# A change to a kernel

A Trainium2 kernel in raw Bass. Each change is traced through the code before it is run; then its result is given, and at the end why.

## The inputs

The reference program's inputs, by name, type and shape:

~~~text
x: float32 [6250, 64]
src: int32 [200000]
dst: int32 [200000]
edge_attr_64: float32 [200000, 64]
edge_weight: float32 [200000]
L0_gnn_weights: float32 [5]
L0_gnn_Wgcn: float32 [64, 64]
L0_gnn_bgcn: float32 [64]
L0_gnn_Wsage_s: float32 [64, 64]
L0_gnn_Wsage_n: float32 [64, 64]
L0_gnn_bsage: float32 [64]
L0_gnn_gin_eps: float32 []
L0_gnn_Wgin: float32 [64, 64]
L0_gnn_bgin: float32 [64]
L0_gnn_Wgc1: float32 [64, 64]
L0_gnn_Wgc2: float32 [64, 64]
L0_gnn_bgc: float32 [64]
L0_gnn_Wedge: float32 [64, 64]
L0_gnn_bedge: float32 [64]
~~~

## The kernel

This version passes the check below. Lines that stand in the diff are not repeated here, as marked.

~~~python
from contextlib import ExitStack
import concourse.bass as bass
import numpy as np
from concourse import mybir
F32 = mybir.dt.float32
BF16 = mybir.dt.bfloat16
I32 = mybir.dt.int32
U32 = mybir.dt.uint32
ALU = mybir.AluOpType
ACT = mybir.ActivationFunctionType
AX = mybir.AxisListType
P = 128
N, D = 6250, 64
E = 200000
TILES = 8
# ... lines 16 to 25 stand in the diff
SUMS = NPAD + WINDOW
TROW = D + 4
BLOCK = 3 * D + TROW
DEG_CHUNKS = 2
FAR = 1.0e6
EPS = 1e-5
GROUP = 7
assert CHUNKS == STEPS * UNROLL and NT % GROUP == 0 and UNROLL == 2 * DEG_CHUNKS
def build(nc, x, src, dst, edge_attr, edge_weight, mix, Wgcn, bgcn, Wsage_s, Wsage_n, bsage,
          gin_eps, Wgin, bgin, Wgc1, Wgc2, bgc, Wedge, bedge, out):
    ctx = ExitStack()
    with ctx:
        def sb(name, shape, dt=F32):
            return ctx.enter_context(nc.sbuf_tensor(name, shape, dt))
        def pb(name, shape):
            return ctx.enter_context(nc.psum_tensor(name, shape, F32))
        def sem(name):
            return ctx.enter_context(nc.semaphore(name))
        table = nc.dram_tensor("node_table", [NPAD, TROW], F32, kind="Internal").ap()
        LOW, HIGH = P, CHUNKS - P
        groups = ((0, P), (1, HIGH))
# ... lines 47 to 59 stand in the diff
        unfit_any = sb("unfit_any", [P, 1])
        fits = sb("fits", [P, 1])
        base = sb("base", [P, 2])
        base_row = sb("base_row", [1, CHUNKS], I32)
        passes = sb("passes", [1, 1], I32)
        e_src = sb("e_src", [P, CHUNKS, TILES], U32)
        e_dst = sb("e_dst", [P, CHUNKS, TILES])
        e_win = sb("e_win", [P, CHUNKS, TILES], BF16)
        e_tmp = sb("e_tmp", [P, CHUNKS, TILES])
        e_w = sb("e_w", [P, CHUNKS, TILES])
        w_parts = sb("w_parts", [P, CHUNKS, TILES, 4], BF16)
# ... lines 71 to 81 stand in the diff
        inv_root = sb("inv_root", [P, NT])
        inv_count = sb("inv_count", [P, NT])
        table_sb = sb("table_sb", [P, NT, TROW])
        idx = sb("idx", [P, UNROLL, TILES], U32)
        wroot = sb("wroot", [P, UNROLL, TILES])
        sums = sb("sums", [P, 2, SUMS])
        xT = area[0:D + 1, :]
        W_in = sb("W_in", [P, 7, D])
        b_in = sb("b_in", [D + 1, 5, D])
        mix_sb = sb("mix_sb", [P, 5])
        eps_sb = sb("eps_sb", [P, 1])
# ... lines 93 to 111 stand in the diff
        dve_chain, pass_step = sem("dve_chain"), sem("pass_step")
        pool_chain = sem("pool_chain")
# ... lines 114 to 125 stand in the diff
        wroot_ready, summed_in = sem("wroot_ready"), sem("summed_in")
        feat_ready = sem("feat_ready")
        chunk_product = sem("chunk_product")
        added = sem("added")
        weights_mixed = sem("weights_mixed")
        out_product, out_taken = sem("out_product"), sem("out_taken")
        centred, squared, var_ready, root_ready = sem("centred"), sem("squared"), sem("var_ready"), sem("root_ready")
        out_ready, stored = sem("out_ready"), sem("stored")
        FLIPS = 3 * 2 * (TILES // 4)
# ... lines 135 to 153 stand in the diff
            cut = full - full % 16
            v = t[0:full * NT, :].rearrange("(p t) d -> p t d", t=NT)
            rest = N - full * NT
            return ((v[0:cut], rows[0:cut]), (v[cut:full], rows[cut:full]),
                    (t[full * NT:N, :].rearrange("(p t) d -> p t d", p=1), rows[full:full + 1, 0:rest]))
# ... lines 159 to 167 stand in the diff
                sp.dma_start(to, of).then_inc(x_loaded, 16)
            sp.wait_ge(table_ready, 1)
            sp.dma_start(table.rearrange("(p t) d -> p (t d)", p=P),
                         table_sb[:, :, :].rearrange("p t d -> p (t d)")).then_inc(table_stored, 16)
            sp.wait_ge(base_stored, 1)
            n_pass = sp.value_load(passes[0:1, 0:1], min_val=1, max_val=WINDOWS)
            with sp.Fori(0, n_pass) as v:
                with sp.Fori(0, STEPS) as i:
                    for u in range(UNROLL):
                        c = i * UNROLL + u
                        start = c * CHUNK
                        if u == UNROLL - 1:
                            start = nc.s_assert_within(start - (c // (CHUNKS - 1)) * ((CHUNKS - 1) * CHUNK - LAST_START),
                                                       min_val=0, max_val=LAST_START,
                                                       skip_runtime_bounds_check_because="the last chunk is moved back")
                        sp.wait_ge(feat_ready, v * CHUNKS + c + 1)
# ... lines 184 to 210 stand in the diff
            with pool.Fori(0, n_pass) as v:
                with pool.Fori(0, STEPS) as i:
                    for u in range(UNROLL):
                        it = v * CHUNKS + i * UNROLL + u
                        pool.wait_ge(staged, it + 1)
                        pool.wait_ge(chunk_product, it + 1)
                        pool.sem_inc(gathers_begun, 1)
                        for j in range(TILES):
                            nc.gpsimd.indirect_dma_start(
                                out=feat[:, u, j, 3 * D:BLOCK], out_offset=None, in_=table,
                                in_offset=bass.IndirectOffsetOnAxis(ap=idx[:, u, j:j + 1], axis=0),
# ... lines 222 to 228 stand in the diff
                    act.dma_start(W_in[half * D:(half + 1) * D, k, :], W).then_inc(small_loaded, 16)
            for k, b in enumerate((bgcn, bsage, bgin, bgc, bedge)):
# ... lines 231 to 236 stand in the diff
            with act.Fori(0, n_pass) as v:
                with act.Fori(0, STEPS) as i:
                    for s in range(2):
                        step = v * 2 * STEPS + i * 2 + s
                        act.wait_ge(deg_product, step + 1)
                        nc.scalar.copy(w_stage[:, s], w_parts[:, bass.ds(i * UNROLL + s * DEG_CHUNKS, DEG_CHUNKS)]
                                       ).then_inc(w_staged, 1)
            act.wait_ge(root_in, 1)
            nc.scalar.activation(deg_root[:], deg_max[:, :, 0], ACT.Sqrt).then_inc(root_out, 1)
            for q in range(XFLIPS):
# ... lines 247 to 264 stand in the diff
            def link(ins):
# ... lines 266 to 287 stand in the diff
            dve.wait_ge(unfit_counted, 1)
# ... lines 289 to 315 stand in the diff
            dve.wait_ge(w_split, 1)
            n_pass = dve.value_load(passes[0:1, 0:1], min_val=1, max_val=WINDOWS)
            def window(v, count):
                nc.vector.tensor_scalar(e_tmp[:], e_dst[:], win_off[:, 0:1], -1.0, ALU.subtract, ALU.max).then_inc(pass_step, 1)
                dve.wait_ge(pass_step, count + v * 3 + 1)
                nc.vector.tensor_scalar(e_win[:], e_tmp[:], float(WINDOW), None, ALU.min).then_inc(pass_step, 1)
# ... lines 322 to 348 stand in the diff
            dve.wait_ge(deg_nodes, 1)
            nc.vector.tensor_scalar(deg_max[:], misc_ps[:, 0:2 * NT].rearrange("p (t k) -> p t k", k=2), 1.0, None,
                                    ALU.max).then_inc(root_in, 1)
            dve.wait_ge(root_in, 1)
            link(nc.vector.reciprocal(inv_count[:], deg_max[:, :, 1]))
            dve.wait_ge(root_out, 1)
            link(nc.vector.reciprocal(inv_root[:], deg_root[:]))
            dve.wait_ge(x_loaded, X_LOADED)
            nc.vector.tensor_copy(table_sb[:, :, D:D + 1], inv_root[:, :].unsqueeze(2)).then_inc(table_ready, 1)
            dve.wait_ge(small_loaded, 16 * 21)
            GCN, SAGE_S, SAGE_N, GIN, GC1, GC2, EDGE = range(7)
            lo, hi = slice(0, D), slice(D, P)
            def scaled(to, of, by):
                return nc.vector.tensor_scalar(to, of, by, None, ALU.mult)
# ... lines 363 to 375 stand in the diff
            link(plus(W_node[D:D + 1], b_in[D:D + 1, 2], mix_sb[D:D + 1, 2:3]))
            nc.vector.tensor_tensor(out=W_node[lo], in0=W_node[lo], in1=ident[lo, 0:D], op=ALU.add)
            link(plus(W_node[D:D + 1], b_in[D:D + 1, 3], mix_sb[D:D + 1, 3:4]))
            link(plus(W_node[D:D + 1], b_in[D:D + 1, 4], mix_sb[D:D + 1, 4:5]))
            dve.sem_inc(weights_mixed, 1)
            link(nc.vector.memset(win_off[:], 0.0))
# ... lines 382 to 387 stand in the diff
                        turn = v * STEPS + i + 1
                        w = e_w[:, c].unsqueeze(2).to_broadcast([P, TILES, D])
                        dve.wait_ge(chunk_product, it + 1)
                        nc.vector.tensor_tensor(
                            out=hot[:, u], in0=e_win[:, c].unsqueeze(2).to_broadcast([P, TILES, WINDOW]),
                            in1=iota_b[:, :].unsqueeze(1).to_broadcast([P, TILES, WINDOW]), op=ALU.is_equal)
                        dve.wait_ge(gathered[u], turn * (16 * TILES))
                        xs = feat[:, u, :, 3 * D:4 * D]
                        nc.vector.tensor_tensor(out=wroot[:, u], in0=e_w[:, c], in1=feat[:, u, :, 4 * D],
                                                op=ALU.mult).then_inc(wroot_ready, 1)
                        dve.wait_ge(attr_loaded[u], turn * 16)
                        nc.vector.tensor_tensor(out=attr[:, u], in0=attr[:, u], in1=xs, op=ALU.add).then_inc(summed_in, 1)
                        nc.vector.tensor_tensor(out=feat[:, u, :, 2 * D:3 * D], in0=xs, in1=w, op=ALU.mult)
                        dve.wait_ge(wroot_ready, it + 1)
                        nc.vector.tensor_tensor(out=feat[:, u, :, D:2 * D], in0=xs,
                                                in1=wroot[:, u].unsqueeze(2).to_broadcast([P, TILES, D]), op=ALU.mult)
                        dve.wait_ge(summed_in, it + 1)
                        nc.vector.scalar_tensor_tensor(out=feat[:, u, :, 0:D], in0=attr[:, u], scalar=0.0, in1=w,
                                                       op0=ALU.max, op1=ALU.mult).then_inc(feat_ready, 1)
# ... lines 407 to 414 stand in the diff
                            "p (k n) -> p k n", k=2), op=ALU.add).then_inc(added, 1)
                    for u in range(UNROLL):
                        features(u)
# ... lines 418 to 452 stand in the diff
            for g, n in groups:
                last = nc.tensor.transpose(misc_ps[0:1, P + g * P:P + g * P + n], base[0:n, g:g + 1], ident[0:n, 0:n])
            last.then_inc(base_flipped, 1)
            q = 0
            for k, rows in enumerate((row_dst, row_w, row_src)):
                if k == 1:
                    pe.wait_ge(w_loaded, ROWS_LOADED)
# ... lines 460 to 466 stand in the diff
                            pe.wait_ge(flip_used, q - 2)
                        for j in range(4):
                            last = nc.tensor.transpose(flip_ps[(q - 1) % 2][:, j * P:j * P + n],
                                                       v[0:n, 4 * half + j], ident[0:n, 0:n])
                        last.then_inc(flipped, 1)
            pe.wait_ge(base_stored, 1)
            n_pass = pe.value_load(passes[0:1, 0:1], min_val=1, max_val=WINDOWS)
            pe.sem_inc(deg_product, 2)
            with pe.Fori(0, n_pass) as v:
                with pe.Fori(0, STEPS) as i:
                    for s in range(2):
                        step = v * 2 * STEPS + i * 2 + s
                        pe.wait_ge(hot_b_ready, step + 1)
                        pe.wait_ge(w_staged, step + 1)
                        pe.wait_ge(deg_added, step * DEG_CHUNKS + 1)
# ... lines 482 to 488 stand in the diff
                last = nc.tensor.matmul(misc_ps[:, 2 * t:2 * t + 2], deg_sum[:, t:t + (P - 1) * NT + 1:NT], part_sel[:, :],
                                        start=True, stop=True)
            last.then_inc(deg_nodes, 1)
            pe.wait_ge(x_loaded, X_LOADED)
            pe.wait_ge(flip_used, FLIPS)
            for q in range(XFLIPS):
                if q >= 2:
                    pe.wait_ge(x_flip_used, q - 1)
# ... lines 497 to 502 stand in the diff
                        it = v * CHUNKS + i * UNROLL + u
                        pe.wait_ge(feat_ready, it + 1 + UNROLL)
                        pe.wait_ge(added, it + 1)
                        for k in range(2):
                            for j in range(TILES):
                                last = nc.tensor.matmul(acc_ps[u % 2][:, k * WINDOW:(k + 1) * WINDOW],
                                                        feat[:, u, j, 2 * D * k:2 * D * (k + 1)], hot[:, u, j],
# ... lines 510 to 528 stand in the diff
          "L0_gnn_Wgc1", "L0_gnn_Wgc2", "L0_gnn_bgc", "L0_gnn_Wedge", "L0_gnn_bedge")
def kernel(**inputs):
    import concourse.bacc as bacc
    from concourse.bass_utils import run_bass_kernel_spmd
    nc = bacc.Bacc("TRN2", target_bir_lowering=False, num_devices=1)
    arrays, args = {}, []
    for name in INPUTS:
        a = np.ascontiguousarray(inputs[name])
        if a.ndim == 0 or name.endswith("gin_eps"):
            a = a.reshape(1, 1)
        arrays[f"in_{name}"] = a
        args.append(nc.dram_tensor(f"in_{name}", a.shape, mybir.dt.from_np(a.dtype), kind="ExternalInput").ap())
    out = nc.dram_tensor("out", (N, D), F32, kind="ExternalOutput").ap()
    build(nc, *args, out)
    return run_bass_kernel_spmd(nc, [arrays], core_ids=[0]).results[0]["out"]
~~~

## The check

Each version is built for the chip and then run in the instruction-level simulator with its race detector on. The run must end, and the outputs must be finite and agree with the reference within bounds. A version can fail by a data race, a semaphore race, a deadlock, NaN or inf, wrong values, a read of memory that it has not written, or a refusal by the build. The simulator fills memory that was never written with NaN and refuses most reads of bytes that still belong to an earlier tile.

## Change 1, to the kernel above

~~~diff
--- before.py
+++ after.py
@@ -16,10 +16,10 @@
 CHUNK = P * TILES
 CHUNKS = -(-E // CHUNK)
 LAST_START = E - CHUNK
-LAST_NEW = E - (CHUNKS - 1) * CHUNK
+LAST_OLD = (CHUNKS - 1) * CHUNK - LAST_START
 UNROLL = 4
 STEPS = CHUNKS // UNROLL
-WINDOW = 64
+WINDOW = 48
 WINDOWS = -(-N // WINDOW)
 NT = -(-N // P)
 NPAD = P * NT
@@ -47,13 +47,14 @@
         area = sb("area", [P, NPAD])
         raw_src, raw_dst = (area[:, k * 2 * CHUNK:(k + 1) * 2 * CHUNK].bitcast(I32).rearrange("p (g e) -> p g e", g=2)
                             for k in range(2))
+        row_src = area[:, 0:2 * CHUNK].rearrange("p (g e) -> p g e", g=2)
         row_w = area[:, 4 * CHUNK:6 * CHUNK].rearrange("p (g e) -> p g e", g=2)
         attr = sb("attr", [P, UNROLL, TILES, D])
         feat = sb("feat", [P, UNROLL, TILES, BLOCK])
         attr_flat, feat_flat = (t[:, :, :, :].rearrange("p u j b -> p (u j b)") for t in (attr, feat))
-        row_src, row_real = attr_flat[:, 0:CHUNK], attr_flat[:, CHUNK:2 * CHUNK]
         hot = sb("hot", [P, UNROLL, TILES, WINDOW])
-        row_dst = hot[:, :, :, :].rearrange("p u j n -> p (u j n)").rearrange("p (g e) -> p g e", g=2)
+        row_far = hot[:, :, :, :].rearrange("p u j n -> p (u j n)")[:, 0:CHUNK]
+        row_dst = attr_flat[:, 0:2 * CHUNK].rearrange("p (g e) -> p g e", g=2)
         least = sb("least", [P, 2])
         most = sb("most", [P, 2])
         unfit = sb("unfit", [P, 2])
@@ -71,11 +72,12 @@
         ident = sb("ident", [P, P])
         ones = sb("ones", [P, P])
         iota_b = sb("iota_b", [P, WINDOW], BF16)
+        iota_t = sb("iota_t", [P, WINDOW, DEG_CHUNKS * TILES], BF16)
         win_off = sb("win_off", [P, 1])
         part_sel = sb("part_sel", [4, 2])
         part_ones = sb("part_ones", [4, 2])
         w_stage = sb("w_stage", [P, 2, DEG_CHUNKS, TILES, 4], BF16)
-        hot_b = sb("hot_b", [P, 2, DEG_CHUNKS * TILES, WINDOW], BF16)
+        hot_b = sb("hot_b", [P, 2, WINDOW, DEG_CHUNKS * TILES], BF16)
         deg_sum = feat_flat[0:4, 0:SUMS]
         deg_max = sb("deg_max", [P, NT, 2])
         deg_root = sb("deg_root", [P, NT])
@@ -93,19 +95,19 @@
         eps_ln = sb("eps_ln", [P, 1])
         gin_scale = sb("gin_scale", [P, 1])
         W_node = sb("W_node", [D + 1, D])
-        W_low = sb("W_low", [P, 2, D])
-        W_high = sb("W_high", [P, 2, D])
+        W_pair = sb("W_pair", [P, 2, 2, D])
+        h_node = sb("h_node", [P, NT, D])
         h = feat_flat[:, 0:NT * D].rearrange("p (t d) -> p t d", d=D)
-        h_tmp = feat_flat[:, NT * D:(NT + 2 * GROUP) * D].rearrange("p (k t d) -> p k t d", k=2, d=D)
-        squares = attr_flat[:, 0:GROUP * D].rearrange("p (t d) -> p t d", d=D)
+        h_tmp = feat_flat[:, NT * D:(NT + 4 * GROUP) * D].rearrange("p (k t d) -> p k t d", k=4, d=D)
+        squares = attr_flat[:, 0:2 * GROUP * D].rearrange("p (s t d) -> p s t d", s=2, d=D)
         mean = sb("mean", [P, NT])
         var = sb("var", [P, NT])
-        acc_ps = [pb(f"acc_ps{i}", [P, 512]) for i in range(2)]
-        flip_ps = [pb(f"flip_ps{i}", [P, 512]) for i in range(2)]
-        misc_ps = pb("misc_ps", [P, 512])
-        node_ps, gcn_ps, sage_ps = (pb(n, [P, 512]) for n in ("node_ps", "gcn_ps", "sage_ps"))
+        psum = pb("psum", [P, 8 * 512])
+        bank = [psum[:, k * 512:(k + 1) * 512] for k in range(8)]
+        acc_ps, flip_ps, misc_ps, node_ps = bank[0:2], bank[2:4], bank[4], bank[5:7]
+        pair_ps = psum[:, :].rearrange("p (s k t c) -> p s k t c", s=2, k=2, c=2 * D)
         dst_loaded, src_loaded, w_loaded = sem("dst_loaded"), sem("src_loaded"), sem("w_loaded")
-        pad_dst, pad_src, pad_w, pad_x = (sem(f"pad_{n}") for n in ("dst", "src", "w", "x"))
+        far_ready, pad_x, zeroed = sem("far_ready"), sem("pad_x"), sem("zeroed")
         x_loaded, small_loaded = sem("x_loaded"), sem("small_loaded")
         consts = sem("consts")
         gathers_begun, windows_set = sem("gathers_begun"), sem("windows_set")
@@ -114,12 +116,13 @@
         unfit_ready, unfit_counted = sem("unfit_ready"), sem("unfit_counted")
         base_ready, base_flipped, base_stored = sem("base_ready"), sem("base_flipped"), sem("base_stored")
         rows_ready, flipped, flip_used = sem("rows_ready"), sem("flipped"), sem("flip_used")
-        w_split = sem("w_split")
+        w_high, w_split = sem("w_high"), sem("w_split")
         w_staged = sem("w_staged")
         hot_b_ready, deg_product, deg_added = sem("hot_b_ready"), sem("deg_product"), sem("deg_added")
         deg_nodes, root_in, root_out = sem("deg_nodes"), sem("root_in"), sem("root_out")
         table_ready, table_stored = sem("table_ready"), sem("table_stored")
         x_flipped, x_flip_used = sem("x_flipped"), sem("x_flip_used")
+        node_product, node_taken = sem("node_product"), sem("node_taken")
         staged = sem("staged")
         gathered = [sem(f"gathered{u}") for u in range(UNROLL)]
         attr_loaded = [sem(f"attr_loaded{u}") for u in range(UNROLL)]
@@ -135,19 +138,29 @@
         XFLIPS = -(-NT // 4)
         GROUPS = NT // GROUP
         block = ctx.enter_context(nc.Block())
+        flat_w, flat_tmp = (t[:, :, :].rearrange("p c j -> p (c j)") for t in (e_w, e_tmp))
+        parts = w_parts[:, :, :, :].rearrange("p c j k -> p (c j) k")
+        def flip_place(t, g, n, half):
+            return t[:, g * P:g * P + n, 4 * half:4 * half + 4].rearrange("p c j -> p j c")
+        def flip_of(q, n):
+            return flip_ps[(q - 1) % 2].rearrange("p (j c) -> p j c", j=4)[:, :, 0:n]
+        def first_windows(eng, i):
+            return nc.values_load_multi_w_load_instructions(
+                base_row[0:1, bass.ds(i * UNROLL, UNROLL)], engines=(eng.engine,), min_val=0, max_val=N - 1,
+                skip_runtime_bounds_check_because="destinations are nodes")[1]
         def window_at(first, v):
             return nc.s_assert_within(first + v * WINDOW, 0, NPAD,
                                       skip_runtime_bounds_check_because="first is 0 in all passes but the first")
         def rows_of(t, c0, c1):
             return t[c0 * CHUNK:c1 * CHUNK].rearrange("(c e) -> c e", e=CHUNK)
-        FULL = CHUNKS - 1 - P
-        FULL16 = FULL - FULL % 16
         def load_rows(eng, t, rows, loaded):
             eng.dma_start(rows[:, 0, :], rows_of(t, 0, P)).then_inc(loaded, 16)
-            eng.dma_start(rows[0:FULL16, 1, :], rows_of(t, P, P + FULL16)).then_inc(loaded, 16)
-            eng.dma_start(rows[FULL16:FULL, 1, :], rows_of(t, P + FULL16, P + FULL)).then_inc(loaded, 16)
-            eng.dma_start(rows[FULL:FULL + 1, 1, CHUNK - LAST_NEW:],
-                          t[E - LAST_NEW:E].rearrange("(a e) -> a e", a=1)).then_inc(loaded, 16)
+            full = CHUNKS - 1 - P
+            cut = full - full % 16
+            eng.dma_start(rows[0:cut, 1, :], rows_of(t, P, P + cut)).then_inc(loaded, 16)
+            eng.dma_start(rows[cut:full, 1, :], rows_of(t, P + cut, P + full)).then_inc(loaded, 16)
+            eng.dma_start(rows[full:full + 1, 1, :],
+                          t[LAST_START:E].rearrange("(a e) -> a e", a=1)).then_inc(loaded, 16)
         ROWS_LOADED = 4 * 16
         def node_rows(t, rows):
             full = N // NT
@@ -159,9 +172,7 @@
         X_LOADED = 3 * 16
         @block.sync
         def _(sp):
-            sp.wait_ge(pad_dst, 1)
             load_rows(sp, dst, raw_dst, dst_loaded)
-            sp.wait_ge(pad_src, 1)
             load_rows(sp, src, raw_src, src_loaded)
             sp.wait_ge(pad_x, 1)
             for of, to in node_rows(x, table_sb[:, :, 0:D]):
@@ -184,27 +195,47 @@
                         sp.dma_start(attr[:, u, :, :].rearrange("p j d -> p (j d)"),
                                      edge_attr[bass.ds(start, CHUNK), :].rearrange(
                                          "(p j) d -> p (j d)", p=P)).then_inc(attr_loaded[u], 16)
-            sp.wait_ge(out_ready, GROUPS)
-            for to, of in node_rows(out, h):
-                sp.dma_start(to, of).then_inc(stored, 16)
-            sp.wait_ge(stored, X_LOADED)
+            full, rest = N // NT, N % NT
+            cut, n_out = full - full % 16, 0
+            of_full = out[0:full * NT, :].rearrange("(p t) d -> p t d", t=NT)
+            of_last = out[full * NT:N, :].rearrange("(p t) d -> p t d", p=1)
+            for g in range(GROUPS):
+                sp.wait_ge(out_ready, g + 1)
+                t0, t1 = g * GROUP, (g + 1) * GROUP
+                for p0, p1 in ((0, cut), (cut, full)):
+                    sp.dma_start(of_full[p0:p1, t0:t1], h[p0:p1, t0:t1]).then_inc(stored, 16)
+                    n_out += 1
+                if t0 < rest:
+                    sp.dma_start(of_last[:, t0:min(t1, rest)], h[full:full + 1, t0:min(t1, rest)]).then_inc(stored, 16)
+                    n_out += 1
+            sp.wait_ge(stored, 16 * n_out)
         @block.gpsimd
         def _(pool):
-            nc.gpsimd.memset(raw_dst[:, 1, :], int(FAR)).then_inc(pad_dst, 1)
-            nc.gpsimd.memset(raw_src[:, 1, :], 0).then_inc(pad_src, 1)
+            nc.gpsimd.memset(table_sb[:], 0.0).then_inc(pad_x, 1)
+            nc.gpsimd.memset(row_far[:], 0.0).then_inc(pool_chain, 1)
+            pool.wait_ge(pool_chain, 1)
+            nc.gpsimd.affine_select(out=row_far[:, 0:LAST_OLD], in_=row_far[:, 0:LAST_OLD], compare_op=ALU.not_equal,
+                                    fill=FAR, base=-(HIGH - 1), pattern=[[0, LAST_OLD]],
+                                    channel_multiplier=1).then_inc(far_ready, 1)
             nc.gpsimd.iota(iota_b[:], [[1, WINDOW]], base=0, channel_multiplier=0,
+                           allow_small_or_imprecise_dtypes=True).then_inc(consts, 1)
+            nc.gpsimd.iota(iota_t[:], [[1, WINDOW], [0, DEG_CHUNKS * TILES]], base=0, channel_multiplier=0,
                            allow_small_or_imprecise_dtypes=True).then_inc(consts, 1)
             nc.gpsimd.memset(ident[:], 0.0).then_inc(pool_chain, 1)
             nc.gpsimd.memset(ones[:], 1.0).then_inc(consts, 1)
-            pool.wait_ge(pool_chain, 1)
+            pool.wait_ge(pool_chain, 2)
             nc.gpsimd.affine_select(out=ident[:], in_=ident[:], compare_op=ALU.not_equal, fill=1.0, base=0,
                                     pattern=[[-1, P]], channel_multiplier=1).then_inc(consts, 1)
             nc.gpsimd.memset(part_ones[:], 1.0).then_inc(pool_chain, 1)
-            pool.wait_ge(pool_chain, 2)
+            pool.wait_ge(pool_chain, 3)
             nc.gpsimd.affine_select(out=part_sel[:, 0:1], in_=part_ones[:, 0:1], compare_op=ALU.is_ge, fill=0.0,
                                     base=2, pattern=[[0, 1]], channel_multiplier=-1).then_inc(consts, 1)
             nc.gpsimd.affine_select(out=part_sel[:, 1:2], in_=part_ones[:, 1:2], compare_op=ALU.is_ge, fill=0.0,
                                     base=-3, pattern=[[0, 1]], channel_multiplier=1).then_inc(consts, 1)
+            nc.gpsimd.memset(w_parts[:, :, :, 3:4], 1.0).then_inc(zeroed, 1)
+            nc.gpsimd.memset(deg_sum[:], 0.0).then_inc(zeroed, 1)
+            nc.gpsimd.memset(sums[:], 0.0).then_inc(zeroed, 1)
+            nc.gpsimd.memset(W_pair[:], 0.0).then_inc(zeroed, 1)
             pool.wait_ge(table_stored, 16)
             pool.wait_ge(base_stored, 1)
             n_pass = pool.value_load(passes[0:1, 0:1], min_val=1, max_val=WINDOWS)
@@ -222,7 +253,6 @@
                             ).then_inc(gathered[u], 16)
         @block.scalar
         def _(act):
-            act.wait_ge(pad_w, 1)
             load_rows(act, edge_weight, row_w, w_loaded)
             for k, W in enumerate((Wgcn, Wsage_s, Wsage_n, Wgin, Wgc1, Wgc2, Wedge)):
                 for half in range(2):
@@ -231,6 +261,21 @@
                 act.dma_start(b_in[D:D + 1, k, :], b.rearrange("(a d) -> a d", a=1)).then_inc(small_loaded, 16)
             act.dma_start(mix_sb[:, :], mix.rearrange("(a k) -> a k", a=1).to_broadcast([P, 5])).then_inc(small_loaded, 16)
             act.dma_start(eps_sb[:, :], gin_eps.to_broadcast([P, 1])).then_inc(small_loaded, 16)
+            q = FLIPS // 3
+            for to in (e_w, e_src):
+                if to is e_src:
+                    act.wait_ge(src_loaded, ROWS_LOADED)
+                    for g, n in groups:
+                        nc.scalar.copy(row_src[0:n, g], raw_src[0:n, g]).then_inc(rows_ready, 1)
+                for g, n in groups:
+                    for half in range(TILES // 4):
+                        q += 1
+                        act.wait_ge(flipped, q)
+                        nc.scalar.copy(flip_place(to, g, n, half), flip_of(q, n)).then_inc(flip_used, 1)
+                if to is e_w:
+                    act.wait_ge(flip_used, q)
+                    nc.scalar.copy(parts[:, :, 0], flat_w).then_inc(w_high, 1)
+            act.wait_ge(flip_used, FLIPS)
             act.wait_ge(base_stored, 1)
             n_pass = act.value_load(passes[0:1, 0:1], min_val=1, max_val=WINDOWS)
             act.wait_ge(w_split, 1)
@@ -247,18 +292,22 @@
                 n = min(4, NT - 4 * q) * P
                 act.wait_ge(x_flipped, q + 1)
                 nc.scalar.copy(xT[0:D, 4 * P * q:4 * P * q + n], flip_ps[q % 2][0:D, 0:n]).then_inc(x_flip_used, 1)
+            for g in range(GROUPS):
+                act.wait_ge(node_product, g + 1)
+                nc.scalar.copy(h_node[:, g * GROUP:(g + 1) * GROUP],
+                               node_ps[g % 2][:, 0:GROUP * D].rearrange("p (t d) -> p t d", d=D)).then_inc(node_taken, 1)
             with act.Fori(0, n_pass) as v:
                 with act.Fori(0, STEPS) as i:
                     for u in range(UNROLL):
                         act.wait_ge(feat_ready, v * CHUNKS + i * UNROLL + u + 1)
                         nc.scalar.copy(idx[:, u], e_src[:, i * UNROLL + u]).then_inc(staged, 1)
             for g in range(GROUPS):
+                tiles = slice(g * GROUP, (g + 1) * GROUP)
                 act.wait_ge(centred, g + 1)
-                if g:
-                    act.wait_ge(var_ready, g)
-                nc.scalar.activation(squares[:], h[:, g * GROUP:(g + 1) * GROUP], ACT.Square).then_inc(squared, 1)
-            act.wait_ge(var_ready, GROUPS)
-            nc.scalar.activation(deg_root[:], var[:], ACT.Sqrt, bias=eps_ln[:], scale=1.0 / D).then_inc(root_ready, 1)
+                nc.scalar.activation(squares[:, g % 2], h[:, tiles], ACT.Square).then_inc(squared, 1)
+                act.wait_ge(var_ready, g + 1)
+                nc.scalar.activation(deg_root[:, tiles], var[:, tiles], ACT.Sqrt, bias=eps_ln[:], scale=1.0 / D
+                                     ).then_inc(root_ready, 1)
         @block.vector
         def _(dve):
             chain = [0]
@@ -266,22 +315,17 @@
                 chain[0] += 1
                 ins.then_inc(dve_chain, 1)
                 dve.wait_ge(dve_chain, chain[0])
-            nc.vector.memset(row_w[:, 1, :], 0.0).then_inc(pad_w, 1)
             dve.sem_inc(deg_added, DEG_CHUNKS + 1)
             dve.sem_inc(added, 2)
             dve.sem_inc(feat_ready, UNROLL)
-            nc.vector.memset(table_sb[:], 0.0).then_inc(pad_x, 1)
-            nc.vector.memset(deg_sum[:], 0.0)
-            nc.vector.memset(sums[:], 0.0)
             nc.vector.memset(eps_ln[:], EPS)
-            link(nc.vector.memset(w_parts[:], 1.0))
+            nc.vector.memset(least[:], 0.0)
+            link(nc.vector.memset(most[:], 0.0))
             dve.wait_ge(dst_loaded, ROWS_LOADED)
-            for g in range(2):
-                link(nc.vector.tensor_copy(row_dst[:, g], raw_dst[:, g]))
-                nc.vector.tensor_reduce(out=least[:, g:g + 1], in_=row_dst[:, g], axis=AX.X, op=ALU.min)
-                link(nc.vector.scalar_tensor_tensor(out=row_real[:], in0=row_dst[:, g], scalar=float(N), in1=row_dst[:, g],
-                                                    op0=ALU.is_lt, op1=ALU.mult))
-                link(nc.vector.tensor_reduce(out=most[:, g:g + 1], in_=row_real[:], axis=AX.X, op=ALU.max))
+            for g, n in groups:
+                nc.vector.tensor_reduce(out=least[0:n, g:g + 1], in_=raw_dst[0:n, g], axis=AX.X, op=ALU.min)
+                last = nc.vector.tensor_reduce(out=most[0:n, g:g + 1], in_=raw_dst[0:n, g], axis=AX.X, op=ALU.max)
+            link(last)
             link(nc.vector.tensor_tensor(out=unfit[:], in0=most[:], in1=least[:], op=ALU.subtract))
             link(nc.vector.tensor_scalar(unfit[:], unfit[:], WINDOW - 0.5, None, ALU.is_gt))
             nc.vector.tensor_reduce(out=unfit_any[:], in_=unfit[:], axis=AX.X, op=ALU.max).then_inc(unfit_ready, 1)
@@ -289,27 +333,19 @@
             link(nc.vector.tensor_scalar(fits[:], misc_ps[:, 0:1], 0.5, None, ALU.is_lt))
             nc.vector.tensor_scalar(passes[:], fits[0:1, :], 1.0 - WINDOWS, float(WINDOWS), ALU.mult, ALU.add)
             link(nc.vector.tensor_scalar(base[:], least[:], fits[:, 0:1], None, ALU.mult))
-            for g, n in groups:
-                last = nc.vector.tensor_scalar(row_dst[0:n, g], row_dst[0:n, g], base[0:n, g:g + 1], None, ALU.subtract)
-            last.then_inc(base_ready, 1)
+            nc.vector.tensor_scalar(row_dst[:, 0], raw_dst[:, 0], base[:, 0:1], None, ALU.subtract)
+            dve.wait_ge(far_ready, 1)
+            nc.vector.scalar_tensor_tensor(out=row_dst[0:HIGH, 1], in0=raw_dst[0:HIGH, 1], scalar=base[0:HIGH, 1:2],
+                                           in1=row_far[0:HIGH], op0=ALU.subtract, op1=ALU.add).then_inc(base_ready, 1)
             dve.wait_ge(base_flipped, 1)
             nc.vector.tensor_copy(base_row[:], misc_ps[0:1, P:P + CHUNKS]).then_inc(base_stored, 1)
-            dve.wait_ge(src_loaded, ROWS_LOADED)
             q = 0
-            for k, to in enumerate((e_dst, e_w, e_src)):
-                for g, n in groups:
-                    if k == 2:
-                        nc.vector.tensor_copy(row_src[0:n], raw_src[0:n, g]).then_inc(rows_ready, 1)
-                    for half in range(TILES // 4):
-                        q += 1
-                        dve.wait_ge(flipped, q)
-                        nc.vector.tensor_copy(
-                            to[:, g * P:g * P + n, 4 * half:4 * half + 4].rearrange("p c j -> p j c"),
-                            flip_ps[(q - 1) % 2][:, :].rearrange("p (j c) -> p j c", j=4)[:, :, 0:n]).then_inc(flip_used, 1)
-            dve.wait_ge(flip_used, FLIPS)
-            flat_w, flat_tmp = (t[:, :, :].rearrange("p c j -> p (c j)") for t in (e_w, e_tmp))
-            parts = w_parts[:, :, :, :].rearrange("p c j k -> p (c j) k")
-            link(nc.vector.tensor_copy(parts[:, :, 0], flat_w))
+            for g, n in groups:
+                for half in range(TILES // 4):
+                    q += 1
+                    dve.wait_ge(flipped, q)
+                    nc.vector.tensor_copy(flip_place(e_dst, g, n, half), flip_of(q, n)).then_inc(flip_used, 1)
+            dve.wait_ge(w_high, 1)
             link(nc.vector.tensor_tensor(out=flat_tmp, in0=flat_w, in1=parts[:, :, 0], op=ALU.subtract))
             link(nc.vector.tensor_copy(parts[:, :, 1], flat_tmp))
             nc.vector.tensor_tensor(out=parts[:, :, 2], in0=flat_tmp, in1=parts[:, :, 1], op=ALU.subtract).then_inc(w_split, 1)
@@ -322,27 +358,27 @@
                 nc.vector.tensor_scalar(win_off[:], win_off[:], float(WINDOW), None, ALU.add).then_inc(pass_step, 1)
                 dve.wait_ge(pass_step, count + v * 3 + 3)
                 dve.sem_inc(windows_set, 1)
-            dve.wait_ge(consts, 5)
+            dve.wait_ge(consts, 6)
             link(nc.vector.memset(win_off[:], 0.0))
+            dve.wait_ge(zeroed, 4)
             with dve.Fori(0, n_pass) as v:
                 window(v, 0)
                 with dve.Fori(0, STEPS) as i:
+                    firsts = first_windows(dve, i)
                     for s in range(2):
                         step = v * 2 * STEPS + i * 2 + s
                         dve.wait_ge(deg_product, step + 1)
                         tiles = e_win[:, bass.ds(i * UNROLL + s * DEG_CHUNKS, DEG_CHUNKS)].rearrange("p c j -> p (c j)")
                         nc.vector.tensor_tensor(
-                            out=hot_b[:, s], in0=tiles.unsqueeze(2).to_broadcast([P, DEG_CHUNKS * TILES, WINDOW]),
-                            in1=iota_b[:, :].unsqueeze(1).to_broadcast([P, DEG_CHUNKS * TILES, WINDOW]),
-                            op=ALU.is_equal).then_inc(hot_b_ready, 1)
+                            out=hot_b[:, s], in0=tiles.unsqueeze(1).to_broadcast([P, WINDOW, DEG_CHUNKS * TILES]),
+                            in1=iota_t[:, :, :], op=ALU.is_equal).then_inc(hot_b_ready, 1)
                     for s in range(2):
                         step = v * 2 * STEPS + i * 2 + s
                         dve.wait_ge(deg_product, step + 3)
                         for k in range(DEG_CHUNKS):
-                            c = i * UNROLL + s * DEG_CHUNKS + k
-                            at = dve.value_load(base_row[0:1, bass.ds(c, 1)], min_val=0, max_val=N - 1)
-                            to = deg_sum[:, bass.ds(window_at(at, v), WINDOW)]
-                            dve.wait_ge(deg_added, v * CHUNKS + c + DEG_CHUNKS + 1)
+                            u = s * DEG_CHUNKS + k
+                            to = deg_sum[:, bass.ds(window_at(firsts[u], v), WINDOW)]
+                            dve.wait_ge(deg_added, v * CHUNKS + i * UNROLL + u + DEG_CHUNKS + 1)
                             nc.vector.tensor_tensor(out=to, in0=to, in1=acc_ps[s][0:4, k * WINDOW:(k + 1) * WINDOW],
                                                     op=ALU.add).then_inc(deg_added, 1)
             link(nc.vector.memset(xT[D:D + 1, :], 1.0))
@@ -363,13 +399,13 @@
             def plus(to, of, by):
                 return nc.vector.scalar_tensor_tensor(out=to, in0=of, scalar=by, in1=to, op0=ALU.mult, op1=ALU.add)
             link(nc.vector.tensor_scalar(gin_scale[:], eps_sb[:], 1.0, mix_sb[:, 2:3], ALU.add, ALU.mult))
-            scaled(W_low[lo, 0], W_in[lo, EDGE], mix_sb[lo, 4:5])
-            scaled(W_high[hi, 0], W_in[hi, GCN], mix_sb[hi, 0:1])
-            scaled(W_high[hi, 1], W_in[hi, SAGE_N], mix_sb[hi, 1:2])
-            scaled(W_low[lo, 1], W_in[lo, GIN], mix_sb[lo, 2:3])
+            scaled(W_pair[lo, 0, 0], W_in[lo, EDGE], mix_sb[lo, 4:5])
+            scaled(W_pair[hi, 0, 1], W_in[hi, GCN], mix_sb[hi, 0:1])
+            scaled(W_pair[hi, 1, 1], W_in[hi, SAGE_N], mix_sb[hi, 1:2])
+            scaled(W_pair[lo, 1, 0], W_in[lo, GIN], mix_sb[lo, 2:3])
             nc.vector.tensor_scalar(W_node[lo], W_in[lo, SAGE_S], mix_sb[lo, 1:2], None, ALU.mult)
             link(scaled(W_node[D:D + 1], b_in[D:D + 1, 0], mix_sb[D:D + 1, 0:1]))
-            plus(W_low[lo, 1], W_in[lo, GC2], mix_sb[lo, 3:4])
+            plus(W_pair[lo, 1, 0], W_in[lo, GC2], mix_sb[lo, 3:4])
             plus(W_node[lo], W_in[lo, GIN], gin_scale[lo])
             link(plus(W_node[D:D + 1], b_in[D:D + 1, 1], mix_sb[D:D + 1, 1:2]))
             plus(W_node[lo], W_in[lo, GC1], mix_sb[lo, 3:4])
@@ -382,6 +418,7 @@
             with dve.Fori(0, n_pass) as v:
                 window(v, n_pass * 3)
                 with dve.Fori(0, STEPS) as i:
+                    firsts = first_windows(dve, i)
                     def features(u):
                         c = i * UNROLL + u
                         it = v * CHUNKS + c
@@ -407,8 +444,7 @@
                     def add(u):
                         c = i * UNROLL + u
                         it = v * CHUNKS + c
-                        at = dve.value_load(base_row[0:1, bass.ds(c, 1)], min_val=0, max_val=N - 1)
-                        to = sums[:, :, bass.ds(window_at(at, v), WINDOW)]
+                        to = sums[:, :, bass.ds(window_at(firsts[u], v), WINDOW)]
                         dve.wait_ge(chunk_product, it + 1 + UNROLL)
                         dve.wait_ge(added, it + 2)
                         nc.vector.tensor_tensor(out=to, in0=to, in1=acc_ps[u % 2][:, 0:2 * WINDOW].rearrange(
@@ -418,35 +454,32 @@
                         if u:
                             add(u - 1)
                     add(UNROLL - 1)
+            def per_node(t, tiles):
+                return t[:, tiles].unsqueeze(2).to_broadcast([P, GROUP, D])
             for g in range(GROUPS):
-                tiles = slice(g * GROUP, (g + 1) * GROUP)
-                cols = GROUP * D
-                def per_node(t):
-                    return t[:, tiles].unsqueeze(2).to_broadcast([P, GROUP, D])
-                def ps(t):
-                    return t[:, 0:cols].rearrange("p (t d) -> p t d", d=D)
+                tiles, s = slice(g * GROUP, (g + 1) * GROUP), g % 2
+                relu_gcn, wx_sage = (pair_ps[:, s, k, 0:GROUP] for k in range(2))
+                t0, t1 = h_tmp[:, 2 * s], h_tmp[:, 2 * s + 1]
                 dve.wait_ge(out_product, g + 1)
-                nc.vector.tensor_tensor(out=h_tmp[:, 0], in0=ps(gcn_ps), in1=per_node(inv_root), op=ALU.mult)
-                link(nc.vector.tensor_tensor(out=h_tmp[:, 1], in0=ps(sage_ps), in1=per_node(inv_count), op=ALU.mult))
-                link(nc.vector.tensor_tensor(out=h_tmp[:, 0], in0=h_tmp[:, 0], in1=h_tmp[:, 1], op=ALU.add))
-                nc.vector.tensor_tensor(out=h[:, tiles], in0=ps(node_ps), in1=h_tmp[:, 0], op=ALU.add).then_inc(out_taken, 1)
+                nc.vector.tensor_tensor(out=t0, in0=relu_gcn[:, :, D:2 * D], in1=per_node(inv_root, tiles), op=ALU.mult)
+                nc.vector.tensor_tensor(out=t1, in0=wx_sage[:, :, D:2 * D], in1=per_node(inv_count, tiles), op=ALU.mult)
+                link(nc.vector.tensor_tensor(out=h[:, tiles], in0=relu_gcn[:, :, 0:D], in1=h_node[:, tiles], op=ALU.add))
+                link(nc.vector.tensor_tensor(out=t0, in0=t0, in1=t1, op=ALU.add))
+                nc.vector.tensor_tensor(out=h[:, tiles], in0=wx_sage[:, :, 0:D], in1=h[:, tiles], op=ALU.add).then_inc(out_taken, 1)
                 dve.wait_ge(out_taken, g + 1)
+                link(nc.vector.tensor_tensor(out=h[:, tiles], in0=h[:, tiles], in1=t0, op=ALU.add))
                 link(nc.vector.tensor_reduce(out=mean[:, tiles], in_=h[:, tiles], axis=AX.X, op=ALU.add))
                 link(nc.vector.tensor_scalar(mean[:, tiles], mean[:, tiles], 1.0 / D, None, ALU.mult))
-                nc.vector.tensor_tensor(out=h[:, tiles], in0=h[:, tiles], in1=per_node(mean), op=ALU.subtract).then_inc(centred, 1)
+                nc.vector.tensor_tensor(out=h[:, tiles], in0=h[:, tiles], in1=per_node(mean, tiles), op=ALU.subtract).then_inc(centred, 1)
                 dve.wait_ge(squared, g + 1)
-                nc.vector.tensor_reduce(out=var[:, tiles], in_=squares[:], axis=AX.X, op=ALU.add).then_inc(var_ready, 1)
-            dve.wait_ge(root_ready, 1)
-            link(nc.vector.reciprocal(var[:], deg_root[:]))
-            for g in range(GROUPS):
-                tiles = slice(g * GROUP, (g + 1) * GROUP)
-                nc.vector.tensor_tensor(out=h[:, tiles], in0=h[:, tiles],
-                                        in1=var[:, tiles].unsqueeze(2).to_broadcast([P, GROUP, D]),
-                                        op=ALU.mult).then_inc(out_ready, 1)
+                nc.vector.tensor_reduce(out=var[:, tiles], in_=squares[:, s], axis=AX.X, op=ALU.add).then_inc(var_ready, 1)
+                dve.wait_ge(root_ready, g + 1)
+                link(nc.vector.reciprocal(var[:, tiles], deg_root[:, tiles]))
+                nc.vector.tensor_tensor(out=h[:, tiles], in0=h[:, tiles], in1=per_node(var, tiles), op=ALU.mult).then_inc(out_ready, 1)
         @block.tensor
         def _(pe):
             pe.sem_inc(chunk_product, UNROLL)
-            pe.wait_ge(consts, 5)
+            pe.wait_ge(consts, 6)
             pe.wait_ge(unfit_ready, 1)
             nc.tensor.matmul(misc_ps[:, 0:1], ones[:], unfit_any[:], start=True, stop=True).then_inc(unfit_counted, 1)
             pe.wait_ge(base_ready, 1)
@@ -460,7 +493,7 @@
                 for g, n in groups:
                     if k == 2:
                         pe.wait_ge(rows_ready, g + 1)
-                    v = (rows[:, g] if k < 2 else rows[:, :]).rearrange("c (p j) -> c j p", j=TILES)
+                    v = rows[:, g].rearrange("c (p j) -> c j p", j=TILES)
                     for half in range(TILES // 4):
                         q += 1
                         if q > 2:
@@ -482,7 +515,7 @@
                         for k in range(DEG_CHUNKS):
                             for j in range(TILES):
                                 last = nc.tensor.matmul(acc_ps[s][0:4, k * WINDOW:(k + 1) * WINDOW], w_stage[:, s, k, j],
-                                                        hot_b[:, s, k * TILES + j], start=(j == 0), stop=(j == TILES - 1))
+                                                        hot_b[:, s, :, k * TILES + j], start=(j == 0), stop=(j == TILES - 1))
                         last.then_inc(deg_product, 1)
             pe.wait_ge(deg_added, n_pass * CHUNKS + DEG_CHUNKS + 1)
             for t in range(NT):
@@ -497,6 +530,16 @@
                 for t in range(4 * q, min(4 * q + 4, NT)):
                     last = nc.tensor.transpose(flip_ps[q % 2][0:D, (t % 4) * P:(t % 4 + 1) * P], table_sb[:, t, 0:D], ident[:])
                 last.then_inc(x_flipped, 1)
+            pe.wait_ge(weights_mixed, 1)
+            pe.wait_ge(x_flip_used, XFLIPS)
+            for g in range(GROUPS):
+                if g >= 2:
+                    pe.wait_ge(node_taken, g - 1)
+                for n in range(GROUP):
+                    t = g * GROUP + n
+                    last = nc.tensor.matmul(node_ps[g % 2][:, n * D:(n + 1) * D], xT[:, t * P:(t + 1) * P], W_node[:, :],
+                                            start=True, stop=True)
+                last.then_inc(node_product, 1)
             with pe.Fori(0, n_pass) as v:
                 with pe.Fori(0, STEPS) as i:
                     for u in range(UNROLL):
@@ -510,19 +553,15 @@
                                                         start=(j == 0), stop=(j == TILES - 1))
                         last.then_inc(chunk_product, 1)
             pe.wait_ge(added, n_pass * CHUNKS + 2)
-            pe.wait_ge(weights_mixed, 1)
-            pe.wait_ge(x_flip_used, XFLIPS)
+            pe.wait_ge(node_taken, GROUPS)
             for g in range(GROUPS):
-                if g:
-                    pe.wait_ge(out_taken, g)
-                for n in range(GROUP):
-                    t, to = g * GROUP + n, slice(n * D, (n + 1) * D)
-                    nodes = slice(t, t + (P - 1) * NT + 1, NT)
-                    nc.tensor.matmul(node_ps[:, to], sums[0:D, 0, nodes], W_low[0:D, 0], start=True, stop=False)
-                    nc.tensor.matmul(node_ps[:, to], sums[0:D, 1, nodes], W_low[0:D, 1], start=False, stop=False)
-                    nc.tensor.matmul(node_ps[:, to], xT[:, t * P:(t + 1) * P], W_node[:, :], start=False, stop=True)
-                    nc.tensor.matmul(gcn_ps[:, to], sums[D:P, 0, nodes], W_high[D:P, 0], start=True, stop=True)
-                    last = nc.tensor.matmul(sage_ps[:, to], sums[D:P, 1, nodes], W_high[D:P, 1], start=True, stop=True)
+                if g >= 2:
+                    pe.wait_ge(out_taken, g - 1)
+                for k in range(2):
+                    for n in range(GROUP):
+                        t = g * GROUP + n
+                        last = nc.tensor.matmul(pair_ps[:, g % 2, k, n], sums[:, k, t:t + (P - 1) * NT + 1:NT],
+                                                W_pair[:, k].rearrange("p a d -> p (a d)"), start=True, stop=True)
                 last.then_inc(out_product, 1)
 INPUTS = ("x", "src", "dst", "edge_attr_64", "edge_weight", "L0_gnn_weights", "L0_gnn_Wgcn", "L0_gnn_bgcn",
           "L0_gnn_Wsage_s", "L0_gnn_Wsage_n", "L0_gnn_bsage", "L0_gnn_gin_eps", "L0_gnn_Wgin", "L0_gnn_bgin",
~~~

### Trace

1. The hunks, in order.
- Constants: `LAST_OLD` = 195·1024 − 198976 = 704; `WINDOW` 64 to 48; so `SUMS` = 6272 + 48 = 6320 and `WINDOWS` = 131.
- Views: `row_src` moves onto `raw_src`'s bytes in `area`; `row_dst` moves to `attr_flat`; `row_far` lies in `hot`.
- Tiles: `iota_t`, a transposed `hot_b`, `W_pair`, `h_node`; one 16 KiB `psum` cut into banks, with `pair_ps` over all of it.
- Semaphores: `far_ready`, `zeroed`, `w_high`, `node_product`, `node_taken` added; three pads removed.
- Loads: the last chunk is loaded whole; pad waits go. Stores go out per group.
- Pool: takes the memsets of `table_sb`, `w_parts`, `deg_sum`, `sums`, `W_pair`.
- ACT: takes the flips of `e_w` and `e_src`, the high weight part, the node copies and a square root per group.
- DVE: minima from `raw_dst`, the `e_dst` flips only, new epilogue.
- PE: strided `hot_b`, early node matmuls, paired output matmuls.

2. Window and last chunk. `affine_select` fills FAR at partition 67, columns 0:704, which are the edges chunk 194 already has. `scalar_tensor_tensor` adds it, so those destinations clamp to 48 and match none of iota 0..47; 48 is exact in bf16. An unfit chunk leads to 131 passes, the last offset being 130·48 = 6240, inside 6320. Rows 68..127 of group 1 are never read, because reductions, copies and transposes use `0:n`, and `least`/`most` are cleared first. `row_far` is 1024 of the 1536 floats in `hot`, and DVE waits `far_ready`. This closes.

3. `row_src` over `raw_src`. ACT cannot overwrite destinations here: `raw_dst` is the next 2·`CHUNK` columns of `area`. Even so, ACT writes `row_src` after `act.wait_ge(flipped, 8)`; PE's flips follow its `base_ready` wait, and that increment sits on DVE's last read of `raw_dst`. Ordered.

4. Space. In bytes per partition the large tiles are: area 25088, attr 8192, feat 33280, hot 6144, four edge tables 25088, e_win 3136, w_parts 12544, hot_b 3072, iota_t 1536, table_sb 13328, sums 50560, h_node 12544, and W_in with b_in 3072. The small ones bring the sum near 203000. The Trainium skill's SBUF page leaves about 208 KiB, 212992 bytes, so over 9 KiB stays free.

5. PSUM and the epilogue. `pair_ps[:, s, k]` is 1024 floats, two banks; slots t 0..3 lie in one and 4..6 in the next, so no matmul crosses a bank. s=0 uses banks 0-3 and s=1 banks 4-7. Does g=0 or 1 hit acc, flip, misc or node data still in use? PE first waits `added` for all chunks and `node_taken` = 7, and earlier `x_flip_used`. Group 2 waits `out_taken` 1, attached to group 0's last PSUM read. `h_node` reaches DVE through `node_taken`, PE and `out_product`. `W_pair` places EDGE/GCN in k=0 and GIN+GC2/SAGE_N in k=1, as the four slices read them. Squares alternate over two slots, guarded by `var_ready`. Stores: full 127, rest 27, cut 112, n_out 14 + 4 = 18, which is the count waited for. All consistent.

6. The flip handshake. FLIPS = 12, q = 1..4 for dst, 5..8 for w, 9..12 for src. PE keeps `pe.wait_ge(flip_used, q - 2)` on two banks. DVE increments `flip_used` for q=1..4; ACT now increments the same semaphore from q=5. Can a wait be met by the wrong copy? PE passes q=5 at `flip_used` 3, so DVE has done 1..3. PE writes flip 5 into bank `(5-1)%2` = 0 and raises `flipped` to 5. ACT may then copy flip 5 and increment, while DVE's copy of flip 4 only waits `flipped` 4.

7. At q=6 PE waits `flip_used` 4 and writes bank 5%2 = 1, the bank of flip 4. The value 4 can be DVE's 1..3 plus ACT's fifth, with DVE still reading flip 4. Does anything order ACT's fifth copy behind DVE's fourth? ACT's waits before it are only `flipped`; PE's extra wait at k=1 is `w_loaded`, a DMA count. `w_high` and `rows_ready` come later. So nothing does: two engines' increments compete for one threshold. The total waits (8 and 12) are sound, since they need every increment; the intermediate one is not.

8. The moved memset of `w_parts[:, :, :, 3:4]`. Who orders it before its reader? The old code linked it on DVE ahead of `w_split`. Now Pool raises `zeroed`, after all six `consts`, and only DVE waits `zeroed` 4, just before the degree loop. ACT's reader is `nc.scalar.copy(w_stage[:, s], w_parts[...])` after `flip_used`, `base_stored`, `w_split` and `deg_product` step + 1. For steps 0 and 1 `deg_product` is met by `pe.sem_inc(deg_product, 2)`. PE's chain reaches Pool only up to `consts` 6, and `w_split` precedes DVE's `zeroed` wait. So ACT's first two copies, over chunks 0..3, have no order against the memset; step 2 is covered, since a real product needs `hot_b_ready`. An unordered access stands here too.

9. Remaining places. `deg_sum`, `sums` and `W_pair` are written or read first after DVE's `zeroed` wait. `table_sb` goes through `pad_x` to the loads. `pool_chain` counts 1, 2, 3 match their waits. `consts` has six increments: two iotas, ones, ident and two for `part_sel`. The strided `hot_b[:, s, :, k*TILES+j]` takes 48 elements at step 16, partitions from dim 0. Node matmuls wait `weights_mixed`, which follows the linked memset of `xT` row 64.

10. Weighing. Two orderings are missing: the `flip_used` threshold that DVE and ACT increments can both meet, and the unguarded read of column 3 of `w_parts`. Both hold on the printed lines, whatever the timing. The first comes during the index flips, well before the degree loop; the second only when ACT stages weights, after `w_split`. The forecast is a semaphore race on `flip_used`, with the `w_parts` data race next behind it.

Verdict before the run: it fails with a semaphore race (chance of passing: 6 in 100).

### Result

The version failed with a semaphore race.

~~~text
SemaphoreRace: Activation (I-379) increments semaphore 121:flip_used from 4 to 5 and is not ordered after PE (I-1217)'s wait for it >= 4, which can be met by DVE (I-631) (incremented it to 4) and also by this update: on hardware the wait may pass after either.
~~~

## Trying a fix

Step 7 holds: Activation (I-379) is ACT's q=5 copy raising flip_used from 4 to 5; PE (I-1217) is the q=6 wait for 4; DVE (I-631) is flip 4. Step 8's unordered Pool memset of w_parts column 3 is mended alongside.

~~~diff
--- before.py
+++ after.py
@@ -263,4 +263,5 @@
             act.dma_start(eps_sb[:, :], gin_eps.to_broadcast([P, 1])).then_inc(small_loaded, 16)
             q = FLIPS // 3
+            act.wait_ge(flip_used, q)
             for to in (e_w, e_src):
                 if to is e_src:
@@ -275,4 +276,5 @@
                 if to is e_w:
                     act.wait_ge(flip_used, q)
+                    act.wait_ge(zeroed, 4)
                     nc.scalar.copy(parts[:, :, 0], flat_w).then_inc(w_high, 1)
             act.wait_ge(flip_used, FLIPS)
~~~

ACT's first increment now follows DVE's fourth, so PE's threshold 4 means flips 1 to 4. DVE needs no ACT copy for these, so no cycle arises. Waiting for all four zeroed increments before the high-part copy also orders the column 3 read; Pool reaches those memsets without outside waits. Space and totals stay the same. The remaining risk is a fault in the rewritten epilogue or node matmuls that the early stop hid. Chance of passing: 83 in 100.

The patched version passed the check.

The run confirms that ACT's wait for DVE's fourth `flip_used` increment removes the race, and nothing else fails in the simulator; the patched version was not run on a chip. This cures it, giving up overlap of ACT's flip 5 with DVE's flip 4. The `zeroed` hunk, not tested alone, asks for 4, though the `w_parts` memset is the first increment; a wait for 1 before ACT's degree loop would order the reader.

## Why change 1 failed

For a wait for at least a count, an increment that the wait did not count is safe when ordered after the wait; it is also safe when ordered after the increments that the wait counted. Before the change, DVE made every `flip_used` increment, in program order. After it, ACT's first increment was ordered neither after PE's wait for 4 nor after DVE's fourth increment. A chip could be harmed: by the Trainium skill's PSUM page, a TensorE write meeting a VectorE read in one bank and quadrant raises an error and mostly spoils the read.

The trace in hindsight. The forecast was right. Step 7 decided it, with step 6's setup. Step 4's total includes small tiles partly declared in left-out lines; the version did get past the build. Step 8's second fault, ACT's unordered first two reads of `w_parts` column 3, was not reported in the failing version, since the check stopped at the semaphore race. The code bears it out, but no run showed it. The patched version no longer has it: `act.wait_ge(zeroed, 4)` stands before ACT's copy of the high part, and so before the degree loop.

To carry over. When part of a copy loop moves to a second engine but keeps incrementing the same semaphore, take each intermediate threshold and ask whether the new engine's increment can stand in for an unfinished one of the old engine; waits for the full total can be sound while these are not.
